# A change to a kernel

A Trainium2 kernel in Tile for eight cores. Each change is traced through the code before it is run; then its result is given, and at the end why.

## The inputs

From the reference program:

~~~python
kernel_name = 'mk_hybrid_d1_jaxref_r8_9e6b59'
~~~

The reference program's inputs, by name, type and shape, before any split over the cores:

~~~text
L0_attn_a_x: bfloat16 [8, 256, 256]
L0_attn_a_w_qkv: bfloat16 [256, 768]
L0_attn_a_w_out: bfloat16 [256, 256]
L0_attn_a_q_gain: bfloat16 [16]
L0_attn_b_key: bfloat16 [2, 256, 256]
L0_attn_b_value: bfloat16 [2, 256, 256]
L0_attn_b_Wqkv: bfloat16 [768, 256]
L0_attn_b_Wproj: bfloat16 [256, 256]
L0_attn_b_bproj: bfloat16 [256]
L0_ffn_router_w: bfloat16 [256, 64]
L0_ffn_router_bias: bfloat16 [64]
L0_ffn_wg: bfloat16 [64, 256, 64]
L0_ffn_wu: bfloat16 [64, 256, 64]
L0_ffn_wd: bfloat16 [64, 64, 256]
L0_ffn_swg: bfloat16 [2, 256, 256]
L0_ffn_swu: bfloat16 [2, 256, 256]
L0_ffn_swd: bfloat16 [2, 256, 256]
~~~

## The kernel

This version passes the check below.

~~~python
import numpy as np
import concourse.bass as bass
from concourse import mybir
from concourse.kernels.custom_comms.mesh import tile_mesh_allgather_device, tile_mesh_alltoall_device
BF = mybir.dt.bfloat16
F16 = mybir.dt.float16
F32 = mybir.dt.float32
I32 = mybir.dt.int32
ALU = mybir.AluOpType
ACTF = mybir.ActivationFunctionType
X = mybir.AxisListType.X
GROUPS = [list(range(8))]
def input_shard_spec():
    return {"L0_attn_a_x": (("core_a", "core_b", "hbm"), None, None)}
def _rope_tables():
    half = 8
    inv = 10000.0 ** (-np.arange(half, dtype=np.float32) / half)
    th = np.arange(256, dtype=np.float32)[:, None] * inv[None, :].astype(np.float32)
    c, s = np.cos(th).astype(np.float32), np.sin(th).astype(np.float32)
    C = np.concatenate([c, c], axis=1)
    S = np.concatenate([-s, s], axis=1)
    t = np.stack([C, S], axis=1)
    return np.ascontiguousarray(t.reshape(2, 128, 32).transpose(1, 0, 2).reshape(128, 64)).astype(np.float32)
def kernel(tc, ins, outs):
    nc = tc.nc
    out = outs[0]
    I = {k[3:]: v[tuple(slice(None) for _ in v.shape)] for k, v in ins.items()}
    import contextlib
    st = contextlib.ExitStack()
    with st:
        cst = st.enter_context(tc.tile_pool(name="cst", bufs=1))
        wp = st.enter_context(tc.tile_pool(name="wp", bufs=1))
        act = st.enter_context(tc.tile_pool(name="act", bufs=2))
        per = st.enter_context(tc.tile_pool(name="per", bufs=1))
        psG = st.enter_context(tc.tile_pool(name="psG", bufs=4, space=bass.MemoryType.PSUM))
        psS = st.enter_context(tc.tile_pool(name="psS", bufs=2, space=bass.MemoryType.PSUM))
        psY = st.enter_context(tc.tile_pool(name="psY", bufs=1, space=bass.MemoryType.PSUM))
        psM = st.enter_context(tc.tile_pool(name="psM", bufs=1, space=bass.MemoryType.PSUM))
        V, A, P, T, SY = nc.vector, nc.scalar, nc.gpsimd, nc.tensor, nc.sync
        xin = per.tile([128, 2, 256], BF, name="xin")
        for t in range(2):
            SY.dma_start(out=xin[:, t, :], in_=I["attn_a_x"][0, t * 128:(t + 1) * 128, :])
        wqkv = wp.tile([128, 2, 768], BF, name="wqkv")
        SY.dma_start(out=wqkv[:], in_=I["attn_a_w_qkv"].rearrange("(c p) n -> p c n", p=128))
        gain = cst.tile([128, 16], BF, name="gain")
        SY.dma_start(out=gain[:], in_=I["attn_a_q_gain"][:].unsqueeze(0).to_broadcast([128, 16]))
        rope = cst.tile([128, 2, 2, 16], F32, name="rope")
        table = nc.inline_tensor(_rope_tables(), name="ropetab")
        P.dma_start(rope[:].rearrange("p a b c -> p (a b c)"), table[:])
        wout = wp.tile([128, 2, 256], BF, name="wout")
        SY.dma_start(out=wout[:], in_=I["attn_a_w_out"].rearrange("(c p) n -> p c n", p=128))
        rw = wp.tile([128, 2, 64], BF, name="rw")
        SY.dma_start(out=rw[:], in_=I["ffn_router_w"].rearrange("(c p) n -> p c n", p=128))
        rb = cst.tile([128, 64], BF, name="rb")
        SY.dma_start(out=rb[:], in_=I["ffn_router_bias"][:].unsqueeze(0).to_broadcast([128, 64]))
        swg = wp.tile([128, 2, 2, 256], BF, name="swg")
        swu = wp.tile([128, 2, 2, 256], BF, name="swu")
        swd = wp.tile([128, 4, 256], BF, name="swd")
        for dst, src in ((swg, "ffn_swg"), (swu, "ffn_swu")):
            for c in range(2):
                SY.dma_start(out=dst[:, c, :, :], in_=I[src][:, c * 128:(c + 1) * 128, :].rearrange("s p h -> p s h"))
        SY.dma_start(out=swd[:], in_=I["ffn_swd"].rearrange("s (c p) d -> p (s c) d", p=128))
        wg = wp.tile([128, 2, 64, 64], BF, name="wg")
        wu = wp.tile([128, 2, 64, 64], BF, name="wu")
        wd = wp.tile([128, 32, 256], BF, name="wd")
        for q in range(4):
            e0, e1 = q * 16, q * 16 + 16
            for dst, src in ((wg, "ffn_wg"), (wu, "ffn_wu")):
                for c in range(2):
                    SY.dma_start(out=dst[:, c, e0:e1, :],
                                 in_=I[src][e0:e1, c * 128:(c + 1) * 128, :].rearrange("e p f -> p e f"))
            SY.dma_start(out=wd[:, q * 8:q * 8 + 8, :],
                         in_=I["ffn_wd"][e0:e1, :, :].rearrange("(p2 e2) f d -> (e2 f) p2 d", e2=2))
        wb = wp.tile([128, 6, 256], BF, name="wb")
        wv4 = I["attn_b_Wqkv"].rearrange("(nh j hn) d -> j nh hn d", j=3, hn=16)
        for j in range(3):
            for hh in range(2):
                SY.dma_start(out=wb[:, j * 2 + hh, :], in_=wv4[j, hh * 8:(hh + 1) * 8, :, :])
        wpj = wp.tile([128, 2, 256], BF, name="wpj")
        SY.dma_start(out=wpj[:], in_=I["attn_b_Wproj"].rearrange("(c p) n -> p c n", p=128))
        bpj = cst.tile([128, 256], BF, name="bpj")
        SY.dma_start(out=bpj[:], in_=I["attn_b_bproj"][:].unsqueeze(0).to_broadcast([128, 256]))
        ident = cst.tile([128, 128], BF, name="ident")
        P.memset(ident[:], 1.0)
        P.affine_select(out=ident[:], in_=ident[:], pattern=[[1, 128]], compare_op=ALU.is_equal,
                        fill=0.0, base=0, channel_multiplier=-1)
        identF = cst.tile([128, 128], F32, name="identF")
        P.tensor_copy(out=identF[:], in_=ident[:])
        identH = cst.tile([128, 128], F16, name="identH")
        P.tensor_copy(out=identH[:], in_=ident[:])
        ones = cst.tile([128, 128], BF, name="ones")
        P.memset(ones[:], 1.0)
        mhalf = cst.tile([128, 1], F32, name="mhalf")
        P.memset(mhalf[:], -0.5)
        def stats(xt):
            bs = act.tile([128, 6], F32, name="bs")
            V.bn_stats(out=bs[:], in_=xt)
            mv = act.tile([128, 2], F32, name="mv")
            V.bn_aggr(out=mv[:], in_=bs[:])
            ve = act.tile([128, 1], F32, name="ve")
            V.tensor_scalar(out=ve[:], in0=mv[:, 1:2], scalar1=1e-5, scalar2=None, op0=ALU.add)
            rs = act.tile([128, 1], F32, name="rs")
            P.tensor_tensor(out=rs[:], in0=ve[:], in1=mhalf[:], op=ALU.pow)
            return mv[:, 0:1], ve[:], rs[:]
        def layernorm(xt, dt):
            m, ve, rs = stats(xt)
            xn = act.tile([128, 256], dt, name="xn" + str(dt))
            V.tensor_scalar(out=xn[:], in0=xt, scalar1=m, scalar2=rs, op0=ALU.subtract, op1=ALU.mult)
            return xn
        def rsqrt(dst, src, n):
            h = act.tile([128, n], I32, name="rsq_h")
            V.tensor_scalar(out=h[:], in0=src.bitcast(I32), scalar1=1, scalar2=None, op0=ALU.logical_shift_right)
            y = act.tile([128, n], F32, name="rsq_y")
            V.tensor_scalar(out=y[:].bitcast(I32), in0=h[:], scalar1=-1.0, scalar2=float(0x5F1FFFF9),
                            op0=ALU.mult, op1=ALU.add)
            y = y[:]
            for it, (a, b) in enumerate(((0.703952253, 0.703952253 * 2.38924456), (0.5, 1.5))):
                t = act.tile([128, n], F32, name="rsq_t")
                V.tensor_tensor(out=t[:], in0=y, in1=src, op=ALU.mult)
                t2 = act.tile([128, n], F32, name="rsq_t2")
                V.scalar_tensor_tensor(out=t2[:], in0=t[:], scalar=-a, in1=y, op0=ALU.mult, op1=ALU.mult)
                y2 = dst if it == 1 else act.tile([128, n], F32, name="rsq_y2")[:]
                V.scalar_tensor_tensor(out=y2, in0=t2[:], scalar=b, in1=y, op0=ALU.add, op1=ALU.mult)
                y = y2
        qk = {}
        vv = {}
        for t in range(2):
            qk["a", t] = per.tile([128, 32, 32], F32, name=f"qka{t}")
            vv["a", t] = per.tile([128, 16, 32], F32, name=f"va{t}")
            qk["b", t] = per.tile([128, 32, 32], F16, name=f"qkb{t}")
            vv["b", t] = per.tile([128, 16, 17], F16, name=f"vb{t}")
            for L in "ab":
                P.memset(qk[L, t][:], 0.0)
            P.memset(vv["a", t][:], 0.0)
            P.memset(qk["a", t][:, 16:32, 16:17], 1.0)
            P.memset(vv["a", t][:, :, 16:17], 1.0)
            P.memset(vv["b", t][:, :, 16:17], 1.0)
        for t in range(2):
            V.scalar_tensor_tensor(out=qk["a", t][:, 0:16, 16], in0=gain[:], scalar=-1.0, in1=gain[:],
                                   op0=ALU.mult, op1=ALU.min)
        qkT = {L: per.tile([128, 2, 2, 4, 128], F32 if L == "a" else F16, name=f"qkT{L}") for L in "ab"}
        wbT = wp.tile([128, 2, 768], BF, name="wbT")
        wpT = wp.tile([128, 2, 256], BF, name="wpT")
        def prep_b():
            wpp = wp.tile([128, 2, 2, 8, 16], BF, name="wpp")
            for o in range(2):
                P.tensor_copy(out=wpp[:, o, :, :, :], in_=wpj[:, o, :].rearrange("p (R a d) -> p a R d", a=2, d=16))
            for c in range(2):
                for half in range(2):
                    pt = psM.tile([128, 3, 128], BF, name="misc")
                    for r in range(3):
                        T.transpose(pt[:, r, :], wb[:, half * 3 + r, c * 128:(c + 1) * 128], ident[:])
                    A.copy(out=wbT[:, c, half * 384:(half + 1) * 384], in_=pt[:].rearrange("p a b -> p (a b)"))
            for a in range(2):
                pt = psM.tile([128, 2, 128], BF, name="misc")
                for o in range(2):
                    T.transpose(pt[:, o, :], wpp[:, o, a, :, :].rearrange("p R d -> p (R d)"), ident[:])
                A.copy(out=wpT[:, a, :], in_=pt[:].rearrange("p a b -> p (a b)"))
        woutF = wp.tile([128, 2, 256], F32, name="woutF")
        P.tensor_copy(out=woutF[:], in_=wout[:])
        rwF = wp.tile([128, 2, 64], F32, name="rwF")
        P.tensor_copy(out=rwF[:], in_=rw[:])
        csum = wp.tile([128, 768], F32, name="csum")
        def colsum():
            pa = psG.tile([128, 512], F32, name="big")
            pb = psG.tile([128, 256], F32, name="big")
            for c in range(2):
                T.matmul(pa[:], lhsT=ones[:], rhs=wqkv[:, c, 0:512], start=(c == 0), stop=(c == 1))
            for c in range(2):
                T.matmul(pb[:], lhsT=ones[:], rhs=wqkv[:, c, 512:768], start=(c == 0), stop=(c == 1))
            A.activation(out=csum[:, 0:512], in_=pa[:], func=ACTF.Copy, scale=-1.0)
            A.activation(out=csum[:, 512:768], in_=pb[:], func=ACTF.Copy, scale=-1.0)
        def qkv_a(t):
            xt = xin[:, t, :]
            px = psM.tile([128, 2, 128], BF, name="misc")
            for c in range(2):
                T.transpose(px[:, c, :], xin[:, t, c * 128:(c + 1) * 128], ident[:])
            xT = act.tile([128, 2, 128], BF, name="xT")
            A.copy(out=xT[:], in_=px[:])
            m, ve, rs = stats(xt)
            pqk = psG.tile([128, 512], F32, name="big")
            for c in range(2):
                T.matmul(pqk[:], lhsT=xT[:, c, :], rhs=wqkv[:, c, 0:512], start=(c == 0), stop=(c == 1))
            pv = psG.tile([128, 256], F32, name="big")
            for c in range(2):
                T.matmul(pv[:], lhsT=xT[:, c, :], rhs=wqkv[:, c, 512:768], start=(c == 0), stop=(c == 1))
            dst = qk["a", t]
            raw = act.tile([128, 32, 16], F32, name="raw", bufs=1)
            V.scalar_tensor_tensor(out=raw[:].rearrange("p h d -> p (h d)"), in0=csum[:, 0:512], scalar=m, in1=pqk[:],
                                   op0=ALU.mult, op1=ALU.add)
            sq = act.tile([128, 32, 16], F32, name="sq", bufs=1)
            A.activation(out=sq[:], in_=raw[:], func=ACTF.Square)
            v0 = act.tile([128, 256], F32, name="v0", bufs=1)
            V.scalar_tensor_tensor(out=v0[:], in0=csum[:, 512:768], scalar=m, in1=pv[:], op0=ALU.mult, op1=ALU.add)
            A.activation(out=vv["a", t][:, :, 0:16], in_=v0[:].rearrange("p (h d) -> p h d", d=16), func=ACTF.Copy, scale=rs)
            ep = act.tile([128, 1], F32, name="ep")
            V.tensor_scalar(out=ep[:], in0=ve, scalar1=1e-6, scalar2=None, op0=ALU.mult)
            ss = act.tile([128, 32], F32, name="ss")
            V.tensor_reduce(out=ss[:], in_=sq[:], axis=X, op=ALU.add)
            V.tensor_scalar(out=ss[:], in0=ss[:], scalar1=ep[:], scalar2=None, op0=ALU.add)
            ri = act.tile([128, 32], F32, name="ri")
            rsqrt(ri[:], ss[:], 32)
            V.tensor_tensor(out=ri[:, 0:16], in0=ri[:, 0:16], in1=gain[:], op=ALU.mult)
            rv = raw[:].rearrange("p (h two) d -> p h two d", two=2)
            dv = dst[:].rearrange("p (h two) d -> p h two d", two=2)
            riv = ri[:].rearrange("p (h two) -> p h two", two=2)
            V.tensor_tensor(out=dv[:, :, 1, 0:16], in0=rv[:, :, 1, :],
                            in1=riv[:, :, 1:2].to_broadcast([128, 16, 16]), op=ALU.mult)
            r1 = act.tile([128, 16, 16], F32, name="r1", bufs=1)
            r2 = act.tile([128, 16, 16], F32, name="r2", bufs=1)
            nrm = rv[:, :, 0, :]
            V.tensor_tensor(out=r1[:], in0=nrm, in1=rope[:, t, 0:1, :].to_broadcast([128, 16, 16]), op=ALU.mult)
            V.tensor_tensor(out=r2[:, :, 0:8], in0=nrm[:, :, 8:16],
                            in1=rope[:, t, 1:2, 0:8].to_broadcast([128, 16, 8]), op=ALU.mult)
            V.tensor_tensor(out=r2[:, :, 8:16], in0=nrm[:, :, 0:8],
                            in1=rope[:, t, 1:2, 8:16].to_broadcast([128, 16, 8]), op=ALU.mult)
            V.tensor_tensor(out=r1[:], in0=r1[:], in1=r2[:], op=ALU.add)
            V.tensor_tensor(out=dv[:, :, 0, 0:16], in0=r1[:], in1=riv[:, :, 0:1].to_broadcast([128, 16, 16]), op=ALU.mult)
            for w in range(2):
                pt = psG.tile([128, 4, 128], F32, name="big")
                for c in range(4):
                    T.transpose(pt[:, c, :], dst[:, (w * 4 + c) * 4:(w * 4 + c + 1) * 4, :].rearrange("p h d -> p (h d)"), identF[:])
                (V.tensor_copy if w == 0 else A.copy)(out=qkT["a"][:, t, w, :, :], in_=pt[:])
        def qkv_b(t, xt):
            xn = layernorm(xt, F16)
            pt = psM.tile([128, 2, 128], F16, name="misc")
            for c in range(2):
                T.transpose(pt[:, c, :], xn[:, c * 128:(c + 1) * 128], identH[:])
            xnT = act.tile([128, 2, 128], F16, name="xnTb")
            V.tensor_copy(out=xnT[:], in_=pt[:])
            pqk = psG.tile([128, 512], F32, name="big")
            for c in range(2):
                T.matmul(pqk[:], lhsT=xnT[:, c, :], rhs=wbT[:, c, 0:512], start=(c == 0), stop=(c == 1))
            pv = psG.tile([128, 256], F32, name="big")
            for c in range(2):
                T.matmul(pv[:], lhsT=xnT[:, c, :], rhs=wbT[:, c, 512:768], start=(c == 0), stop=(c == 1))
            A.copy(out=vv["b", t][:, :, 0:16], in_=pv[:].rearrange("p (h d) -> p h d", d=16))
            q3 = pqk[:].rearrange("p (h d) -> p h d", d=16)
            dst = qk["b", t]
            A.activation(out=dst[:, 0:16, 0:16], in_=q3[:, 0:16, :], func=ACTF.Copy, scale=0.25)
            V.tensor_copy(out=dst[:, 16:32, 0:16], in_=q3[:, 16:32, :])
            pt = psG.tile([128, 8, 128], F16, name="big")
            for c in range(8):
                T.transpose(pt[:, c, :], dst[:, c * 4:(c + 1) * 4, :].rearrange("p h d -> p (h d)"), identH[:])
            V.tensor_copy(out=qkT["b"][:, t, 0, :, :], in_=pt[:, 0:4, :])
            A.copy(out=qkT["b"][:, t, 1, :, :], in_=pt[:, 4:8, :])
        PT = {}
        def scores(L, s, t):
            kt = qkT[L]
            for j in range(4):
                ps = psS.tile([128, 4, 128], F32, name="ps")
                for c in range(4):
                    T.matmul(ps[:, c, :], lhsT=kt[32 * j:32 * j + 32, t, 1, c, :],
                             rhs=kt[32 * j:32 * j + 32, s, 0, c, :], start=True, stop=True,
                             tile_position=(32 * j, 0))
                pt = act.tile([128, 4, 128], F32 if L == "a" else BF, name=f"PT{L}{t}", bufs=4 if L == "a" else 5)
                A.activation(out=pt[:], in_=ps[:], func=ACTF.Exp)
                if L == "a" and t == s:
                    P.affine_select(out=pt[:], in_=pt[:], pattern=[[0, 4], [1, 128]], compare_op=ALU.is_ge,
                                    fill=0.0, base=0, channel_multiplier=-1)
                PT[L, s, j, t] = pt
        def finish(L, s):
            tiles = range(s + 1) if L == "a" else range(2)
            if L == "a":
                pd = psM.tile([128, 4, 128], F32, name="misc")
                for j in range(4):
                    for c in range(4):
                        for t in tiles:
                            T.matmul(pd[32 * j:32 * j + 32, c, :], lhsT=vv[L, t][:, c * 4 + j, :], rhs=PT[L, s, j, t][:, c, :],
                                     start=(t == 0), stop=(t == tiles[-1]), tile_position=(0, 32 * j))
                un = act.tile([128, 4, 128], F32, name="un", bufs=1)
                A.copy(out=un[:], in_=pd[:])
                pc = psM.tile([128, 16, 32], F32, name="misc")
                for c in range(4):
                    T.transpose(pc[:, c * 4:(c + 1) * 4, :].rearrange("p h d -> p (h d)"), un[:, c, :], identF[:])
                dt, idn = F32, identF
            else:
                pc = psM.tile([128, 16, 17], F32, name="misc")
                for j in range(4):
                    for c in range(4):
                        h = c * 4 + j
                        for t in tiles:
                            T.matmul(pc[:, h, :], lhsT=PT[L, s, j, t][:, c, :], rhs=vv[L, t][:, h, :],
                                     start=(t == 0), stop=(t == tiles[-1]))
                dt, idn = F16, identH
            rz = act.tile([128, 16, 1], F32, name="rz")
            V.reciprocal(out=rz[:], in_=pc[:, :, 16:17])
            ctx = act.tile([128, 16, 16], dt, name="ctx" + L)
            V.tensor_tensor(out=ctx[:], in0=pc[:, :, 0:16], in1=rz[:].to_broadcast([128, 16, 16]), op=ALU.mult)
            pt = psM.tile([128, 2, 128], dt, name="misc")
            for a in range(2):
                T.transpose(pt[:, a, :], ctx[:, a * 8:(a + 1) * 8, :].rearrange("p h d -> p (h d)"), idn[:])
            ctxT = act.tile([128, 2, 128], dt, name="ctxT" + L)
            V.tensor_copy(out=ctxT[:], in_=pt[:])
            return ctxT
        def project(ctxT, w, xt, xo):
            pp = psM.tile([128, 256], F32, name="misc")
            for c in range(2):
                T.matmul(pp[:], lhsT=ctxT[:, c, :], rhs=w[:, c, :], start=(c == 0), stop=(c == 1))
            V.tensor_tensor(out=xo, in0=pp[:], in1=xt, op=ALU.add)
        combD = {}
        for l in range(2):
            for t in range(2):
                combD[l, t] = nc.dram_tensor(f"combD{l}{t}", [64, 128], F16)
        def head(l, t, xt):
            xn = layernorm(xt, F32)
            pt = psM.tile([128, 2, 128], F32, name="misc")
            for c in range(2):
                T.transpose(pt[:, c, :], xn[:, c * 128:(c + 1) * 128], identF[:])
            xnT = act.tile([128, 2, 128], F16, name="xnTf")
            V.tensor_copy(out=xnT[:], in_=pt[:])
            xnF = act.tile([128, 2, 128], F32, name="xnF", bufs=1)
            A.copy(out=xnF[:], in_=pt[:])
            pr = psM.tile([128, 64], F32, name="misc")
            for c in range(2):
                T.matmul(pr[:], lhsT=xnF[:, c, :], rhs=rwF[:, c, :], start=(c == 0), stop=(c == 1))
            nm = act.tile([128, 1], F32, name="nm")
            V.tensor_reduce(out=nm[:], in_=pr[:], axis=X, op=ALU.max, negate=True)
            E = act.tile([128, 64], F32, name="E")
            A.activation(out=E[:], in_=pr[:], func=ACTF.Exp, bias=nm[:])
            lb = act.tile([128, 64], F32, name="lb")
            V.tensor_tensor(out=lb[:], in0=pr[:], in1=rb[:], op=ALU.add)
            m8 = act.tile([128, 8], F32, name="m8")
            V.max(out=m8[:], in_=lb[:])
            ME = act.tile([128, 64], F32, name="ME")
            zs = act.tile([128, 1], F32, name="zs")
            V.scalar_tensor_tensor(out=ME[:], in0=lb[:], scalar=m8[:, 3:4], in1=E[:], op0=ALU.is_ge, op1=ALU.mult,
                                   accum_out=zs[:])
            rz = act.tile([128, 1], F32, name="rzf")
            V.reciprocal(out=rz[:], in_=zs[:])
            cb = act.tile([128, 64], F16, name="cb")
            V.tensor_scalar(out=cb[:], in0=ME[:], scalar1=rz[:], scalar2=0.5, op0=ALU.mult, op1=ALU.mult)
            pt = psM.tile([64, 128], F16, name="misc")
            T.transpose(pt[:], cb[:], identH[:])
            cbT = act.tile([64, 128], F16, name="cbT")
            V.tensor_copy(out=cbT[:], in_=pt[:])
            A.dma_start(out=combD[l, t][:, :], in_=cbT[:])
            cbc = act.tile([128, 32, 128], F16, name="cbc")
            src = combD[l, t][:, :].rearrange("(q e) n -> e q n", e=2)
            for e in range(2):
                A.dma_start(out=cbc[64 * e:64 * e + 64, :, :], in_=src[e:e + 1, :, :].to_broadcast([64, 32, 128]))
            return xnT, cbc
        def body(xnT, cbc, xt, xo):
            py = psY.tile([128, 256], F32, name="py")
            order = ["s"] + list(range(8))
            for gi, g in enumerate(order):
                pg = psG.tile([128, 4, 128], F32, name="big")
                pu = psG.tile([128, 4, 128], F32, name="big")
                for k in range(4):
                    for dst, W, SW in ((pg, wg, swg), (pu, wu, swu)):
                        for c in range(2):
                            if g == "s":
                                lhsT = SW[:, c, k // 2, (k % 2) * 128:(k % 2) * 128 + 128]
                            else:
                                e = (g * 4 + k) * 2
                                lhsT = W[:, c, e:e + 2, :].rearrange("p e f -> p (e f)")
                            T.matmul(dst[:, k, :], lhsT=lhsT, rhs=xnT[:, c, :], start=(c == 0), stop=(c == 1))
                th = act.tile([128, 4, 128], F16, name="th", bufs=3)
                A.activation(out=th[:], in_=pg[:], func=ACTF.Tanh, scale=0.5)
                sl = act.tile([128, 4, 128], F16, name="sl", bufs=3)
                V.scalar_tensor_tensor(out=sl[:], in0=th[:], scalar=1.0, in1=pg[:], op0=ALU.add, op1=ALU.mult)
                h = act.tile([128, 4, 128], F16, name="h", bufs=10)
                if g == "s":
                    V.scalar_tensor_tensor(out=h[:], in0=sl[:], scalar=0.5, in1=pu[:], op0=ALU.mult, op1=ALU.mult)
                else:
                    V.tensor_tensor(out=h[:], in0=sl[:], in1=pu[:], op=ALU.mult)
                    P.tensor_tensor(out=h[:], in0=h[:], in1=cbc[:, g * 4:g * 4 + 4, :], op=ALU.mult)
                for k in range(4):
                    rhs = swd[:, k, :] if g == "s" else wd[:, g * 4 + k, :]
                    T.matmul(py[:], lhsT=h[:, k, :], rhs=rhs, start=(gi == 0 and k == 0), stop=(gi == 8 and k == 3))
            V.tensor_tensor(out=xo, in0=py[:], in1=xt, op=ALU.add)
        x1 = per.tile([128, 2, 256], F32, name="x1")
        x2 = per.tile([128, 2, 256], F32, name="x2")
        x2b = per.tile([128, 2, 256], F32, name="x2b")
        x3 = per.tile([128, 2, 256], F32, name="x3")
        y = per.tile([128, 2, 256], BF, name="y")
        colsum()
        hd = {}
        qkv_a(0)
        scores("a", 0, 0)
        cT = finish("a", 0)
        project(cT, woutF, xin[:, 0, :], x1[:, 0, :])
        hd[0] = head(0, 0, x1[:, 0, :])
        qkv_a(1)
        scores("a", 1, 0)
        scores("a", 1, 1)
        cT = finish("a", 1)
        project(cT, woutF, xin[:, 1, :], x1[:, 1, :])
        hd[1] = head(0, 1, x1[:, 1, :])
        body(*hd[0], x1[:, 0, :], x2[:, 0, :])
        prep_b()
        qkv_b(0, x2[:, 0, :])
        P.tensor_tensor(out=x2b[:, 0, :], in0=x2[:, 0, :], in1=bpj[:], op=ALU.add)
        scores("b", 0, 0)
        body(*hd[1], x1[:, 1, :], x2[:, 1, :])
        qkv_b(1, x2[:, 1, :])
        P.tensor_tensor(out=x2b[:, 1, :], in0=x2[:, 1, :], in1=bpj[:], op=ALU.add)
        got = []
        def swap(cT, t):
            rcv = per.tile([128, 2, 128], F16, name=f"rcv{t}")
            with tc.collective(replica_groups=GROUPS, shared_outs=[rcv[:]], sems=1) as cc:
                inc = cc.remote_dma_broadcast_einops(rcv[:], cT[:], remote_sem=cc.sems[0],
                                                     rearrange="R (S p) a s -> S (R p) a s")
                cc.wait_inc(cc.sems[0], inc, acquire=[rcv[:]])
            return rcv
        scores("b", 0, 1)
        got.append(swap(finish("b", 0), 0))
        scores("b", 1, 0)
        scores("b", 1, 1)
        cT = finish("b", 1)
        project(got[0], wpT, x2b[:, 0, :], x3[:, 0, :])
        hd[2] = head(1, 0, x3[:, 0, :])
        got.append(swap(cT, 1))
        project(got[1], wpT, x2b[:, 1, :], x3[:, 1, :])
        hd[3] = head(1, 1, x3[:, 1, :])
        for t in range(2):
            body(*hd[2 + t], x3[:, t, :], y[:, t, :])
            ev = per.tile([128, 8, 256], BF, name=f"ev{t}")
            tile_mesh_allgather_device(tc, ev[:], y[:, t, :], "R p f -> S p R f", replica_groups=GROUPS)
            SY.dma_start(out=out[:, t * 128:(t + 1) * 128, :].rearrange("r p d -> p r d"), in_=ev[:])
~~~

## The check

Each version is built for the chip and then run in the instruction-level simulator with its race detector on. The run must end, and the outputs must be finite and agree with the reference within bounds. A version can fail by a data race, a semaphore race, a deadlock, NaN or inf, wrong values, a read of memory that it has not written, or a refusal by the build. The simulator fills memory that was never written with NaN and refuses most reads of bytes that still belong to an earlier tile. Tile gives a tile its slot at its first write; tiles of one tag take their slots in the order in which the code first writes them, while other ready work may be reordered; a deadlock over slots is found when the kernel is built.

## Change 1, to the kernel above

~~~diff
--- before.py
+++ after.py
@@ -32,8 +32,7 @@
         wp = st.enter_context(tc.tile_pool(name="wp", bufs=1))
         act = st.enter_context(tc.tile_pool(name="act", bufs=2))
         per = st.enter_context(tc.tile_pool(name="per", bufs=1))
-        psG = st.enter_context(tc.tile_pool(name="psG", bufs=4, space=bass.MemoryType.PSUM))
-        psS = st.enter_context(tc.tile_pool(name="psS", bufs=2, space=bass.MemoryType.PSUM))
+        psG = st.enter_context(tc.tile_pool(name="psG", bufs=6, space=bass.MemoryType.PSUM))
         psY = st.enter_context(tc.tile_pool(name="psY", bufs=1, space=bass.MemoryType.PSUM))
         psM = st.enter_context(tc.tile_pool(name="psM", bufs=1, space=bass.MemoryType.PSUM))
         V, A, P, T, SY = nc.vector, nc.scalar, nc.gpsimd, nc.tensor, nc.sync
@@ -47,8 +46,11 @@
         rope = cst.tile([128, 2, 2, 16], F32, name="rope")
         table = nc.inline_tensor(_rope_tables(), name="ropetab")
         P.dma_start(rope[:].rearrange("p a b c -> p (a b c)"), table[:])
-        wout = wp.tile([128, 2, 256], BF, name="wout")
-        SY.dma_start(out=wout[:], in_=I["attn_a_w_out"].rearrange("(c p) n -> p c n", p=128))
+        wout = wp.tile([128, 4, 256], BF, name="wout")
+        V.memset(wout[:], 0.0)
+        wo4 = I["attn_a_w_out"].rearrange("(c j d) n -> j d c n", j=4, d=16)
+        for j in range(4):
+            A.dma_start(out=wout[32 * j:32 * j + 16, :, :], in_=wo4[j, :, :, :])
         rw = wp.tile([128, 2, 64], BF, name="rw")
         SY.dma_start(out=rw[:], in_=I["ffn_router_w"].rearrange("(c p) n -> p c n", p=128))
         rb = cst.tile([128, 64], BF, name="rb")
@@ -90,6 +92,12 @@
         P.tensor_copy(out=identH[:], in_=ident[:])
         ones = cst.tile([128, 128], BF, name="ones")
         P.memset(ones[:], 1.0)
+        onesF = cst.tile([128, 32], F32, name="onesF")
+        P.memset(onesF[:], 1.0)
+        maskb = cst.tile([128, 1, 128], BF, name="maskb")
+        P.memset(maskb[:], 0.0)
+        P.affine_select(out=maskb[:], in_=maskb[:], pattern=[[0, 1], [1, 128]], compare_op=ALU.is_ge,
+                        fill=-1e30, base=0, channel_multiplier=-1)
         mhalf = cst.tile([128, 1], F32, name="mhalf")
         P.memset(mhalf[:], -0.5)
         def stats(xt):
@@ -129,11 +137,10 @@
             vv["a", t] = per.tile([128, 16, 32], F32, name=f"va{t}")
             qk["b", t] = per.tile([128, 32, 32], F16, name=f"qkb{t}")
             vv["b", t] = per.tile([128, 16, 17], F16, name=f"vb{t}")
-            for L in "ab":
-                P.memset(qk[L, t][:], 0.0)
-            P.memset(vv["a", t][:], 0.0)
-            P.memset(qk["a", t][:, 16:32, 16:17], 1.0)
-            P.memset(vv["a", t][:, :, 16:17], 1.0)
+            V.memset(qk["a", t][:], 0.0)
+            V.memset(vv["a", t][:], 0.0)
+            P.memset(qk["b", t][:], 0.0)
+            V.memset(qk["a", t][:, 16:32, 16:17], 1.0)
             P.memset(vv["b", t][:, :, 16:17], 1.0)
         for t in range(2):
             V.scalar_tensor_tensor(out=qk["a", t][:, 0:16, 16], in0=gain[:], scalar=-1.0, in1=gain[:],
@@ -156,7 +163,7 @@
                 for o in range(2):
                     T.transpose(pt[:, o, :], wpp[:, o, a, :, :].rearrange("p R d -> p (R d)"), ident[:])
                 A.copy(out=wpT[:, a, :], in_=pt[:].rearrange("p a b -> p (a b)"))
-        woutF = wp.tile([128, 2, 256], F32, name="woutF")
+        woutF = wp.tile([128, 4, 256], F32, name="woutF")
         P.tensor_copy(out=woutF[:], in_=wout[:])
         rwF = wp.tile([128, 2, 64], F32, name="rwF")
         P.tensor_copy(out=rwF[:], in_=rw[:])
@@ -178,6 +185,8 @@
             xT = act.tile([128, 2, 128], BF, name="xT")
             A.copy(out=xT[:], in_=px[:])
             m, ve, rs = stats(xt)
+            if t == 0:
+                colsum()
             pqk = psG.tile([128, 512], F32, name="big")
             for c in range(2):
                 T.matmul(pqk[:], lhsT=xT[:, c, :], rhs=wqkv[:, c, 0:512], start=(c == 0), stop=(c == 1))
@@ -247,34 +256,41 @@
         PT = {}
         def scores(L, s, t):
             kt = qkT[L]
+            mask = L == "a" and t == s
+            ps = [psG.tile([128, 4, 128], F32, name="big") for j in range(4)]
+            if mask:
+                for j in range(4):
+                    T.matmul(ps[j][:], lhsT=ident[:], rhs=maskb[:].to_broadcast([128, 4, 128]), start=True, stop=False)
+            for c in range(4):
+                for j in range(4):
+                    T.matmul(ps[j][:, c, :], lhsT=kt[32 * j:32 * j + 32, t, 1, c, :],
+                             rhs=kt[32 * j:32 * j + 32, s, 0, c, :], start=not mask, stop=True,
+                             tile_position=(32 * j, 0))
             for j in range(4):
-                ps = psS.tile([128, 4, 128], F32, name="ps")
-                for c in range(4):
-                    T.matmul(ps[:, c, :], lhsT=kt[32 * j:32 * j + 32, t, 1, c, :],
-                             rhs=kt[32 * j:32 * j + 32, s, 0, c, :], start=True, stop=True,
-                             tile_position=(32 * j, 0))
-                pt = act.tile([128, 4, 128], F32 if L == "a" else BF, name=f"PT{L}{t}", bufs=4 if L == "a" else 5)
-                A.activation(out=pt[:], in_=ps[:], func=ACTF.Exp)
-                if L == "a" and t == s:
-                    P.affine_select(out=pt[:], in_=pt[:], pattern=[[0, 4], [1, 128]], compare_op=ALU.is_ge,
-                                    fill=0.0, base=0, channel_multiplier=-1)
+                pt = act.tile([128, 4, 128], F32 if L == "a" else BF, name=f"PT{L}{t}", bufs=4 if L == "a" else 6)
+                A.activation(out=pt[:], in_=ps[j][:], func=ACTF.Exp)
                 PT[L, s, j, t] = pt
         def finish(L, s):
             tiles = range(s + 1) if L == "a" else range(2)
             if L == "a":
-                pd = psM.tile([128, 4, 128], F32, name="misc")
-                for j in range(4):
-                    for c in range(4):
-                        for t in tiles:
+                pd = psG.tile([128, 4, 128], F32, name="big")
+                pz = psG.tile([128, 4, 128], F32, name="big")
+                for c in range(4):
+                    for t in tiles:
+                        for j in range(4):
+                            T.matmul(pz[32 * j:32 * j + 32, c, :], lhsT=onesF[:], rhs=PT[L, s, j, t][:, c, :],
+                                     start=(t == 0), stop=(t == tiles[-1]), tile_position=(0, 32 * j))
+                rz = act.tile([128, 4, 128], F32, name="rza", bufs=1)
+                V.reciprocal(out=rz[:], in_=pz[:])
+                for c in range(4):
+                    for t in tiles:
+                        for j in range(4):
                             T.matmul(pd[32 * j:32 * j + 32, c, :], lhsT=vv[L, t][:, c * 4 + j, :], rhs=PT[L, s, j, t][:, c, :],
                                      start=(t == 0), stop=(t == tiles[-1]), tile_position=(0, 32 * j))
-                un = act.tile([128, 4, 128], F32, name="un", bufs=1)
-                A.copy(out=un[:], in_=pd[:])
-                pc = psM.tile([128, 16, 32], F32, name="misc")
-                for c in range(4):
-                    T.transpose(pc[:, c * 4:(c + 1) * 4, :].rearrange("p h d -> p (h d)"), un[:, c, :], identF[:])
-                dt, idn = F32, identF
-            else:
+                ctxT = act.tile([128, 4, 128], F32, name="un", bufs=1)
+                V.tensor_tensor(out=ctxT[:], in0=pd[:], in1=rz[:], op=ALU.mult)
+                return ctxT
+            if True:
                 pc = psM.tile([128, 16, 17], F32, name="misc")
                 for j in range(4):
                     for c in range(4):
@@ -295,8 +311,9 @@
             return ctxT
         def project(ctxT, w, xt, xo):
             pp = psM.tile([128, 256], F32, name="misc")
-            for c in range(2):
-                T.matmul(pp[:], lhsT=ctxT[:, c, :], rhs=w[:, c, :], start=(c == 0), stop=(c == 1))
+            n = w.shape[1]
+            for c in range(n):
+                T.matmul(pp[:], lhsT=ctxT[:, c, :], rhs=w[:, c, :], start=(c == 0), stop=(c == n - 1))
             V.tensor_tensor(out=xo, in0=pp[:], in1=xt, op=ALU.add)
         combD = {}
         for l in range(2):
@@ -329,14 +346,14 @@
             rz = act.tile([128, 1], F32, name="rzf")
             V.reciprocal(out=rz[:], in_=zs[:])
             cb = act.tile([128, 64], F16, name="cb")
-            V.tensor_scalar(out=cb[:], in0=ME[:], scalar1=rz[:], scalar2=0.5, op0=ALU.mult, op1=ALU.mult)
+            V.tensor_scalar(out=cb[:].rearrange("p (e q) -> p q e", e=2), in0=ME[:].rearrange("p (q e) -> p q e", e=2), scalar1=rz[:], scalar2=0.5, op0=ALU.mult, op1=ALU.mult)
             pt = psM.tile([64, 128], F16, name="misc")
             T.transpose(pt[:], cb[:], identH[:])
             cbT = act.tile([64, 128], F16, name="cbT")
             V.tensor_copy(out=cbT[:], in_=pt[:])
             A.dma_start(out=combD[l, t][:, :], in_=cbT[:])
             cbc = act.tile([128, 32, 128], F16, name="cbc")
-            src = combD[l, t][:, :].rearrange("(q e) n -> e q n", e=2)
+            src = combD[l, t][:, :].rearrange("(e q) n -> e q n", e=2)
             for e in range(2):
                 A.dma_start(out=cbc[64 * e:64 * e + 64, :, :], in_=src[e:e + 1, :, :].to_broadcast([64, 32, 128]))
             return xnT, cbc
@@ -374,7 +391,6 @@
         x2b = per.tile([128, 2, 256], F32, name="x2b")
         x3 = per.tile([128, 2, 256], F32, name="x3")
         y = per.tile([128, 2, 256], BF, name="y")
-        colsum()
         hd = {}
         qkv_a(0)
         scores("a", 0, 0)
~~~

### Trace

1. Hunks in order.
 - Pools: `psS` is gone and `psG` goes from `bufs=4` to `bufs=6`.
 - `wout` becomes `[128, 4, 256]`, zeroed on Vector, with four loads on the Scalar queue.
 - `onesF` and `maskb` are added to `cst`.
 - The memsets of `qk` and `vv` move to Vector, and the ones column of `vv["a"]` goes.
 - `woutF` becomes `[128, 4, 256]`.
 - `colsum()` moves into `qkv_a(0)`.
 - `scores` holds four `big` banks, masks by matmul, and gives `PTb0`/`PTb1` `bufs=6`.
 - `finish("a")` uses `pz`/`pd`, adds `rza`, and drops `ctxa` and `ctxTa`.
 - `project` loops over `w.shape[1]`.
 - `cb` is stored in (e q) order, and `combD` is read in that order.

2. PSUM banks. Before: 4+2+1+1 = 8. After: 6+1+1 = 8. Every `big` tile is at most 2 KiB per partition: `[128, 4, 128]` F32 is 2048 B. PSUM fits exactly.

3. Can the `big` slots lock? In `qkv_a(0)` the first writes are `pa`, `pb`, `pqk`, `pv`, then two `pt`: six slots. `scores("a", 0, 0)` wants four, which come free as the `csum` activations and the `raw`/`v0` operations finish. In `finish("a", 0)`, `pz` is written before `pd`, although its `tile()` call is later; the slot follows the first write. Readers of each tile need no later `big` tile. No cycle.

4. PT slots. `PTa0`: four for s=0, released by `finish("a", 0)` before the four of `scores("a", 1, 0)`. `PTb0`: four of six for s=0; s=1 takes two at once and two after `finish("b", 0)`, which comes earlier in the code. No cycle.

5. Mask values. `affine_select` on `maskb` keeps 0 where n − p >= 0 and fills −1e30 elsewhere. `lhsT=ident[:]` copies it: ps[p, n] = mask[p, n], with p the key and n the query. Exp of about −1e30 is 0, and column n always keeps key p = n. A zero of `ident` times −1e30 is a zero, not NaN. The moving operand is 4×128 = 512 bf16 columns, within one bank.

6. Accumulation bits. With the mask, `start=True` covers all 512 columns of `ps[j]`, then `start=not mask` = False adds to each 128-column piece. Without it, each c has `start=True`, clearing the bank's bits, but nothing accumulates afterwards, so data survives. Row tile j writes only bank `ps[j]`, which meets the PSUM rule that different row tiles may not share a bank at once. The mask matmul spans all row groups, so it conflicts with each following row tile in the array, and matmuls start and complete in program order.

7. `finish("a")`. For c=0, t=0: j=0..3 write quadrants 0, 32, 64, 96 of `pz` with `start=True`; t=1 accumulates before c=1 starts. The zero region is per quadrant, so j does not disturb its neighbours. `pd` follows the same order. `pz` rows 32j..32j+31 all hold the positive denominator, as `onesF` is `[128, 32]`. The product has one PSUM input (`pd`) and one SBUF input (`rz`): legal.

8. Layout into `project`. Partition 32j+d of chunk c holds head c*4+j. `"(c j d) n -> j d c n"` puts weight row (c, j, d) at partition 32j+d, chunk c. Partitions 32j+16..31 meet zero weights from `V.memset(wout[:], 0.0)` and zero columns of `vv["a", t]`. `w.shape[1]` is 4 for `woutF` and 2 for `wpT`. Values agree, and the removed ones column has no reader left.

9. `cb` order. cb[e*32+q] = ME[2q+e]; after the transpose, row e*32+q is read by `"(e q) n -> e q n"`. The weight slice `e:e+2` with e=(g*4+k)*2 matches q=g*4+k. Consistent.

10. `colsum()` writes `csum` before `raw` reads it, and its inputs `ones` and `wqkv` are written earlier. The moved memsets precede the gain write and the copies into the same tiles.

11. SBUF growth: `wout` +1024, `woutF` +2048, `onesF` +128, `maskb` +256, the two PTb tags +2048, `rza` +2048; gone are `ctxa` 2×1024 and `ctxTa` 2×1024. Net: 7552 − 4096 = +3456 B. Is there room? Bytes per partition follow, with small tiles rounded to 32 B.

12. `cst`: 32+256+128+512+256+512+256+256+128+256+32 = 2624.
 `wp`: `wqkv` 3072, `wout` 2048, `rw` 256, shared-expert weights 6144, expert weights 49152, `wb` 3072, `wpj` 1024, `wbT` 3072, `wpT` 1024, `wpp` 1024, `woutF` 4096, `rwF` 512, `csum` 3072: 77568.
 `per`: `xin` 1024, `qka` 8192, `va` 4096, `qkb` 4096, `vb` 1088, `qkTa` 8192, `qkTb` 4096, the four x tiles 8192, `y` 1024, `rcv` 1024, `ev` 8192: 49216.

13. `act`: statistics tiles 256, `xn` 2048+1024, rsqrt tags 1280, `xT` 1024, `raw`+`sq`+`v0` 5120, `ep`+`ss`+`ri` 576, `r1`+`r2` 2048, `xnTb` 1024, PTa 16384, PTb 12288, `rza`+`un` 4096, `rz` 128, `ctxb`+`ctxTb` 2048, `xnTf` 1024, `xnF` 1024, router tiles 1792, `cb`+`cbT` 768, `cbc` 16384, `th`+`sl` 6144, `h` 10240: 86720.

14. Total: 2624+77568+49216+86720 = 216128 B. The Trainium skill's SBUF page gives about 208 KiB usable per partition after the 16 KiB descriptor scratch, or 212992 B. The total exceeds that by 3136 B. The earlier kernel comes to 216128 − 3456 = 212672 B, 320 B under. So the count agrees with a passing build, and the old `bufs=5` on PTb looks like the largest that fitted. All pools stay open together in the one `ExitStack`, so no pool gives space back. The rounding of small tiles cannot recover 3136 B.

15. Weighing. Arithmetic, masking, accumulation and slot order all close. The space sum does not: four open pools need 3136 B more than a partition offers, and that is met at build time before any instruction runs. The remaining doubt is that the limit is given as approximate. Forecast: the build refuses for lack of SBUF space.

Verdict before the run: the build refuses it (chance of passing: 21 in 100).

### Result

The version was refused by the build.

~~~text
ValueError: Not enough space for pool "per" with 48.0625 kb per partition, max_allocated=0 in MemoryType.SB. There was 44.84375 kb per partition left
Pool allocated at kernel.py:34
~~~

## Trying a fix

Step 14 found it: "per" needs 48.0625 KiB, the 49216 B of step 12, and 44.84375 KiB is left. The shortfall is 3296 B, against 3136 B in the trace. Moving `rza` and `wout` onto the slots of `sq` and `wbT` frees 4096 B.

~~~diff
--- before.py
+++ after.py
@@ -47,5 +47,5 @@
         table = nc.inline_tensor(_rope_tables(), name="ropetab")
         P.dma_start(rope[:].rearrange("p a b c -> p (a b c)"), table[:])
-        wout = wp.tile([128, 4, 256], BF, name="wout")
+        wout = wp.tile([128, 4, 256], BF, name="wbT")
         V.memset(wout[:], 0.0)
         wo4 = I["attn_a_w_out"].rearrange("(c j d) n -> j d c n", j=4, d=16)
@@ -281,5 +281,5 @@
                             T.matmul(pz[32 * j:32 * j + 32, c, :], lhsT=onesF[:], rhs=PT[L, s, j, t][:, c, :],
                                      start=(t == 0), stop=(t == tiles[-1]), tile_position=(0, 32 * j))
-                rz = act.tile([128, 4, 128], F32, name="rza", bufs=1)
+                rz = act.tile([128, 4, 128], F32, name="sq", bufs=1)
                 V.reciprocal(out=rz[:], in_=pz[:])
                 for c in range(4):
~~~

Both shared slots are already large enough, so 4096 B go and 800 B remain. `wbT` is first written in `prep_b`, after the `woutF` copy has read `wout`. `sq` and `rz` alternate, each last read before the next first write in code order, so no cycle appears. The remaining risk is a fault that the refusal hid, in the mask matmuls or the six `big` slots, which both traced clean. Chance of passing: 86 in 100.

The patched version stopped with an error in the simulator.

~~~text
concourse.bass_interp.WorkerFailure: Worker process crashed during simulation: 1 (exit code 1), 2 (exit code 1), 3 (exit code 1), 4 (exit code 1), 5 (exit code 1), 6 (exit code 1), 7 (exit code 1), 8 (exit code 1)
Worker 1 raised RuntimeError: I-316: start=False matmul into big_304 outside an open accumulation group in that PSUM bank (none started, already stopped, or the data belongs to another group): missing start=True?
(The other workers' errors are in this exception's `raised`, and on stderr.)
~~~

### A second try, on top of the first

The first fault is gone: the build found room, and another fault that it hid shows. The simulator refuses I-316, a `start=False` matmul into `big_304` with no open group in its bank. With `mask` true in `scores`, one 512-column matmul opens a group over each `ps[j]` with `start=True, stop=False`. The c=0 row-tile matmul then carries `stop=True`, which closes it. The c=1 matmul into the same bank has `start=not mask`, False, and finds the group already stopped. The message does not print c; likely I-316 is c=1, j=0. Change 1 set it off by pairing one opening with four stops. Each stop needs its own opening. Masking piece by piece supplies that, with both matmuls on the same columns. `finish` pairs each start and stop already, in layer a in separate quadrants.

~~~diff
--- before.py
+++ after.py
@@ -259,8 +259,8 @@
             mask = L == "a" and t == s
             ps = [psG.tile([128, 4, 128], F32, name="big") for j in range(4)]
-            if mask:
-                for j in range(4):
-                    T.matmul(ps[j][:], lhsT=ident[:], rhs=maskb[:].to_broadcast([128, 4, 128]), start=True, stop=False)
             for c in range(4):
+                if mask:
+                    for j in range(4):
+                        T.matmul(ps[j][:, c, :], lhsT=ident[:], rhs=maskb[:, 0, :], start=True, stop=False)
                 for j in range(4):
                     T.matmul(ps[j][:, c, :], lhsT=kt[32 * j:32 * j + 32, t, 1, c, :],
~~~

Each 128-column group now opens with its mask and closes with its scores before the next `start=True` clears the bank's bits, so finished data stays and every add finds its group open. No tile or slot is added; mask matmuls go from 4 to 16 per call. The main risk is `finish("a", 1)`, where four groups are open at once in different quadrants of one bank; the PSUM rule is per quadrant, so it should hold. Chance of passing: 80 in 100.

The patched version passed the check.

The run confirms both patches together; none of it was run on a chip. They clear both refusals: the pools fit, and every masked piece opens and closes its own group. The second patch only quiets the check: a chip would add the same scores onto the same mask values with either form. The four 512-column mask matmuls become 16 of 128 columns. `rz` and `sq` now take turns in one slot, so each waits for the other's last use. Moving `wout` and piecewise masking were not tested alone. "Each stop needs its own opening" is wider than the run shows: stopping only at c=3 was not tried.

## Why change 1 failed

A pool must fit in what the earlier open pools leave, as the message shows, and all pools stay open in one `ExitStack`. The kernel before the change had 160 B to spare, against a net growth of 3456 B. `per` itself did not grow: `cst` grew by 384 B and `wp` by 3072 B, while `act` gained as much as it lost.

The second rule comes from the simulator's message: a `start=False` matmul that its group check covers must find a group still open in its bank, on a quadrant that it writes. Before the change no mask was added in PSUM. Each score matmul had `start=True, stop=True`, so it opened and closed its own group.

On a chip. The build refuses this version, so no program exists and nothing reaches a chip.

The trace in hindsight. Steps 11 to 14 decided the first refusal. Step 14 subtracts rightly from 212992 B, but the build has less room than that, so two of its figures are false as margins. "exceeds that by 3136 B": the message gives 49216 − 45920 = 3296 B. "320 B under": 3296 against growth of 3456 leaves 160 B. Step 15 repeats the first in "need 3136 B more than a partition offers". The 160 B lie in the limit or in space that no printed line allocates; the Trainium skill calls its 208 KiB approximate.

Step 1 says that the memsets of `qk` and `vv` move to Vector, which is false for layer b: those of `qk["b", t]` and `vv["b", t]` stay on `P`. Neither refusal turns on this.

Step 6 follows the written bits and the `start` flags but not the `stop` flags. By the Trainium skill's PSUM page the last-matmul flag has no observed effect on hardware, so its account of the bits holds there. The check, though, closes the group at the first stop, so step 15's "Arithmetic, masking, accumulation and slot order all close" is false for accumulation under the check. The patched version ran through the six `big` slots and the four groups that `finish("a", 1)` holds open in separate quadrants, and neither was refused.

To carry over. When a change to a nearly full kernel enlarges tiles, adds tiles or raises `bufs`, add up every SBUF pool open at once in bytes: the growth may sit in one pool while a later, unchanged pool is the one refused. A refusal by the build also hides what the simulator would say, so follow each accumulation group's `stop` as well as its `start`.
